# A change to a kernel

A Trainium2 kernel in raw Bass. Each change is traced through the code before it is run; then its result is given, and at the end why.

## The inputs

From the reference program:

~~~python
kernel_name = 'mk_xattn_ffn_d1_seqx_r4_8a6e81'
~~~

The reference program's inputs, by name, type and shape:

~~~text
x: float32 [16, 256, 256]
ctx_768: float32 [16, 77, 192]
L0_xattn_Wq: float32 [256, 512]
L0_xattn_Wk: float32 [192, 512]
L0_xattn_Wv: float32 [192, 512]
L0_xattn_Wo: float32 [512, 256]
L0_xattn_bo: float32 [256]
L0_ffn_wqkv: float32 [2, 256, 1536]
L0_ffn_q_scale: float32 [2, 64]
L0_ffn_k_scale: float32 [2, 64]
L0_ffn_wo: float32 [2, 512, 256]
L0_ffn_ln_g: float32 [2, 256]
L0_ffn_ln_b: float32 [2, 256]
L0_ffn_w1: float32 [2, 256, 1364]
L0_ffn_b1: float32 [2, 1364]
L0_ffn_w2: float32 [2, 682, 256]
L0_ffn_b2: float32 [2, 256]
~~~

## The kernel

This version passes the check below. Parts that the changes do not touch are left out, as marked.

~~~python
from contextlib import ExitStack
import numpy as np
import concourse.bass as bass
from concourse import mybir
F32 = mybir.dt.float32
F32R = mybir.dt.float32r
BF16 = mybir.dt.bfloat16
ALU = mybir.AluOpType
ACT = mybir.ActivationFunctionType
AX = mybir.AxisListType
P = 128
SEQS, T, D = 16, 256, 256
NT = T // P
KC = D // P
HEADS, DH = 8, 64
INNER = HEADS * DH
IC = INNER // P
CTX, CD = 77, 192
LAYERS = 2
ITEMS = LAYERS * SEQS
HID = int(D * 4 * 2 / 3)
FC = -(-HID // P)
TAIL = HID - (FC - 1) * P
TAIL_G = 64
# ... lines 25 to 31 left out
UNITS = 6
# ... lines 33 to 35 left out
def rope_tables():
    half = np.arange(0, DH, 2, dtype=np.float32)
    freq = np.arange(T, dtype=np.float32)[:, None] * (1.0 / 10000.0 ** (half / DH))[None, :]
    base = (half + 0.4 * DH) / (1.4 * DH)
# ... lines 40 to 44 left out
    out = np.empty((2, T, 2, DH), np.float32)
# ... lines 46 to 48 left out
    return np.ascontiguousarray(out.reshape(2, NT, P, 2, DH).transpose(2, 0, 1, 3, 4))
def masks():
    i, j = np.arange(P)[:, None], np.arange(P)[None, :]
    before = np.where(j < i, MASKED, 0.0)
    own = np.where(j > i, MASKED, 0.0)
    return np.concatenate([before, own, before, own, own, own, own, own], 1).astype(np.float32)
def at(n, per, k):
    if isinstance(n, int):
        return n * per + k
    i, c = n
    return i * (2 * per) + (c * per + k)
def of_parity(n):
    return 16 * (n // 2 + 1) if isinstance(n, int) else n[0] * 16 + 16 * (n[1] // 2 + 1)
def plus(n, d):
    return n + d if isinstance(n, int) else (n[0], n[1] + d)
def index(n):
    return n if isinstance(n, int) else n[0] * 2 + n[1]
def later(n):
    return not (isinstance(n, int) and n == 0)
def build(nc, x, ctx_in, xwq, xwk, xwv, xwo, xbo, wqkv, qsc, ksc, wo, lng, lnb, w1, b1, w2, b2, rope, mask, ident, out):
    ctx = ExitStack()
    with ctx:
        def sb(name, shape, dt=F32, where=ctx):
            return where.enter_context(nc.sbuf_tensor(name, shape, dt))
# ... lines 73 to 76 left out
        pb = ctx.enter_context(nc.psum_tensor("pb", [P, 8, 512], F32))
        id_f = sb("id_f", [P, P])
        id_b = sb("id_b", [P, P], BF16)
        mask_b = sb("mask_b", [P, 2, 512], BF16)
        half_neg = sb("half_neg", [P, 2 * HEADS])
        eps_t = sb("eps_t", [P, NT])
        cos_t = sb("cos_t", [P, LAYERS, NT, 2, DH])
        sin_t = sb("sin_t", [P, LAYERS, NT, 2, DH])
        b2_t = sb("b2_t", [P, LAYERS, D])
        bo_t = sb("bo_t", [P, D])
        b1_t = sb("b1_t", [P, LAYERS, 2, FC])
        lng_t = sb("lng_t", [P, LAYERS, KC])
        lnb_t = sb("lnb_t", [P, LAYERS, KC])
# ... lines 90 to 100 left out
        rope_raw = sb("rope_raw", [P, 2, NT, 2, DH], where=X)
        sc_t = sb("sc_t", [P, LAYERS, 2, 2, DH], where=X)
# ... lines 103 to 133 left out
        L = ctx.enter_context(ExitStack())
        x_cur = sb("x_cur", [P, NT, D], where=L)
        x_res = sb("x_res", [P, NT, D], where=L)
        x_orig = sb("x_orig", [P, NT, D], where=L)
# ... lines 138 to 144 left out
        qk_t = sb("qk_t", [P, 2, IC, T], where=L)
        v_t = sb("v_t", [P, 2, NT, INNER], where=L)
        p_t = sb("p_t", [P, 3, 512], where=L)
        pt_t = sb("pt_t", [P, 2, 512], where=L)
        s_nm = sb("s_nm", [P, UNITS, 4], where=L)
        s_sum = sb("s_sum", [P, UNITS, 4], where=L)
        s_inv = sb("s_inv", [P, UNITS, 4], where=L)
# ... lines 152 to 154 left out
        x1b = sb("x1b", [P, NT, D], where=L)
# ... lines 156 to 163 left out
        gl = sb("gl", [P, 2, T], where=L)
# ... lines 165 to 191 left out
        cur_load, res_load, orig_load, shift, x2_store = [sem(n) for n in (
            "cur_load", "res_load", "orig_load", "shift", "x2_store")]
        pe_xt, act_xhi, dve_xlo = sem("pe_xt"), sem("act_xhi"), sem("dve_xlo")
        pe_qkv, act_sq, act_v = sem("pe_qkv"), sem("act_sq"), sem("act_v")
        dve_ss, dve_cl, dve_rope = sem("dve_ss"), sem("dve_cl"), sem("dve_rope")
# ... lines 197 to 199 left out
        pe_pt, act_pt, pe_av, act_ohi, dve_olo = sem("pe_pt"), sem("act_pt"), sem("pe_av"), sem("act_ohi"), sem("dve_olo")
        pe_wo, dve_x1, pool_x1b, pool_x1o = sem("pe_wo"), sem("dve_x1"), sem("pool_x1b"), sem("pool_x1o")
        dve_bst, dve_bmv, pool_eps, pool_rst, dve_h = [sem(n) for n in ("dve_bst", "dve_bmv", "pool_eps", "pool_rst", "dve_h")]
        pe_ht, act_h, dve_hhi, dve_hlo = sem("pe_ht"), sem("act_h"), sem("dve_hhi"), sem("dve_hlo")
        pe_w1, act_gelu, dve_hg, dve_hghi, pool_hglo = [sem(n) for n in ("pe_w1", "act_gelu", "dve_hg", "dve_hghi", "pool_hglo")]
# ... lines 205 to 218 left out
        def x_roles(g):
            whole = isinstance(g, int)
            a = None if whole and g >= SEQS else g
            b = None if whole and not 1 <= g <= SEQS else plus(g, -1)
            d = None if whole and g < 2 else plus(g, -2)
            return a, b, d, (g if whole else g[1]) % 2
        def l_iterations(eng, run, between):
            for layer in range(LAYERS):
                first = layer * SEQS
                between(first)
                run(first)
                between(first + 1)
                run(first + 1)
                between(first + 2)
                peeled = 2 if layer else 4
                for g in range(first + 2, first + peeled):
                    run(g)
                ends = first + SEQS - (2 if layer else 0)
                with eng.Fori((first + peeled) // 2, ends // 2) as i:
                    for u in range(2):
                        run((i, u), layer)
            for g in range(ITEMS - 2, ITEMS + 2):
                run(g)
        def l_roles(g):
            a = g if not isinstance(g, int) or g < ITEMS else None
            b = plus(g, -1) if not isinstance(g, int) or 1 <= g <= ITEMS else None
# ... lines 245 to 250 stand in the diff
            return n // SEQS if isinstance(n, int) else layer
        def seq_of(n, layer):
            return n % SEQS if isinstance(n, int) else n[0] * 2 + (n[1] - layer * SEQS)
        def shifted(t):
            whole = t[:]
            return bass.AP(tensor=whole.tensor, offset=whole.offset, ap=[list(whole.ap[0]), [T + 1, KC], [1, T]])
        block = ctx.enter_context(nc.Block())
        @block.sync
        def _(sp):
            nonlocal CONSTS
            sp.dma_start(id_f[:], ident).then_inc(const_in, 16)
            sp.dma_start(raw_a[:, 0:KC * INNER].rearrange("p (c n) -> p c n", c=KC),
                         xwq.rearrange("(c p) n -> p c n", p=P)).then_inc(raw_a_in, 16)
            sp.dma_start(raw_a[:, KC * INNER:KC * INNER + IC * D].rearrange("p (c n) -> p c n", c=IC),
                         xwo.rearrange("(c p) n -> p c n", p=P)).then_inc(raw_a_in, 16)
            def load_x(n):
                par = (n if isinstance(n, int) else n[1]) % 2
                sp.dma_start(x_in[:, par], one(x_rows, index(n))).then_inc(x_load[par], 16)
                sp.dma_start(c_in[0:CTX, par, 0:CD],
                             ctx_in[bass.ds(index(n), 1)].rearrange("o s d -> s (o d)")).then_inc(c_load[par], 16)
            sp.wait_ge(zero_made, 1)
            load_x(0)
# ... lines 273 to 280 left out
            for layer in range(LAYERS):
                consts.append((b2_t[:, layer], b2[layer].partition_broadcast(P)))
                consts.append((b1_t[:, layer], b1[layer]))
# ... lines 284 to 305 left out
            def run_x(g):
# ... lines 307 to 312 left out
                if not isinstance(g, int) or g < SEQS - 2:
# ... lines 314 to 316 left out
                    load_x(plus(a, 2))
# ... lines 318 to 338 left out
            def run_l(g, layer=None):
                a, b, c, par = l_roles(g)
                if c is not None:
# ... lines 342 to 347 left out
                    if layer_of(c, layer) == LAYERS - 1:
                        sp.dma_start(x_orig[:], one(x1_dram, seq_of(c, layer))).then_inc(orig_load, 16)
                if a is not None and not (isinstance(a, int) and a == ITEMS - 1):
                    sp.wait_ge(pe_xt, at(a, 1, 1))
                    sp.dma_start(x_cur[:], one(y_dram, seq_of(plus(a, 1), layer))).then_inc(cur_load, 16)
                if c is not None:
                    sp.wait_ge(dve_x2, at(c, 1, 1))
                    dst = out_rows if layer_of(c, layer) == LAYERS - 1 else y_dram
# ... lines 356 to 378 left out
        def _(pe):
            def bank(b):
                return pb[:, b]
# ... lines 382 to 399 left out
            def x_scores(b, par, u):
# ... lines 401 to 406 left out
                for k in range(4):
                    r = odd * DH
                    mm = pe.matmul(pb[:, 2 + u % 2, k * P:k * P + CTX], xq_t[r:r + DH, par, k, t * P:t * P + P],
                                   xk_t[r:r + DH, par, k, :], start=True, stop=True)
# ... lines 411 to 418 left out
            def x_values(b, par, u):
# ... lines 420 to 423 left out
                for k in range(4):
                    h = 2 * k + odd
                    r, col = odd * DH, (k % 2) * T + t * P
                    mm = pe.matmul(pb[r:r + DH, 6 + k // 2, col:col + P], x_v[0:CTX, par, h * DH:h * DH + DH],
# ... lines 428 to 460 left out
            def run_x(g):
# ... lines 462 to 490 left out
                if a is not None and not (isinstance(a, int) and a == SEQS - 1):
                    x_turn(plus(a, 1), 1 - par)
# ... lines 493 to 501 left out
            def project(a, t, part):
                b = QKV_BANK[t, part]
                if part < 2 and b < 4 and later(a):
                    pe.wait_ge(act_qkt, at(plus(a, -1), 4, b + 1))
                if part == 2 and b == 2 and later(a):
                    pe.wait_ge(act_qkt, at(plus(a, -1), 4, 3))
                cols = slice(part * INNER, part * INNER + INNER)
                mm = split_product(bank(b), [(xt_hi[:, c * T + t * P:c * T + t * P + P],
                                              xt_lo[:, c * T + t * P:c * T + t * P + P],
                                              wqkv_hi[:, c, cols], wqkv_lo[:, c, cols]) for c in range(KC)], (True,))
                mm.then_inc(pe_qkv, 1)
            def turn_h(c):
                pe.wait_ge(dve_h, at(c, 1, 1))
                for k in range(KC):
                    for t in range(NT):
                        mm = pe.transpose(pb[:, 7, k * T + t * P:k * T + t * P + P], h_n[:, t, k * P:k * P + P], id_f[:])
                mm.then_inc(pe_ht, 1)
            def hidden(a, c, m):
                if m == 0:
                    pe.wait_ge(dve_hhi, at(c, 1, 1))
                    pe.wait_ge(dve_hlo, at(c, 1, 1))
                if m == 2 and a is not None:
                    pe.wait_ge(act_v, at(a, NT, NT))
                if m >= 3:
                    pe.wait_ge(dve_hg, at(c, FC, m - 2))
                for part in range(2 if m < FC - 1 else 1):
                    n = 2 * m + part
                    mm = split_product(pb[:, W1_BANK[m], part * T:part * T + T],
                                       [(w1_hi[:, k, n], w1_lo[:, k, n], h_hi[:, k], h_lo[:, k]) for k in range(KC)],
                                       (True,))
                mm.then_inc(pe_w1, 1)
            def scores(a, b, c, u):
# ... lines 534 to 551 stand in the diff
                pe.wait_ge(dve_pn, at(b, UNITS, u + 1))
                if u == 0 and a is not None:
                    pe.wait_ge(dve_rope, at(a, NT, 2))
                if u >= 2:
                    pe.wait_ge(act_pt, at(b, UNITS, u - 1))
                for k in range(4):
                    mm = pe.transpose(pb[:, 3 + u % 2, k * P:k * P + P], p_t[:, u % 3, k * P:k * P + P], id_f[:])
                mm.then_inc(pe_pt, 1)
            def weigh(a, b, c, par, u):
                pe.wait_ge(act_pt, at(b, UNITS, u + 1))
                if u == 0:
                    pe.wait_ge(act_v, at(b, NT, NT))
                    if c is not None:
                        pe.wait_ge(dve_hg, at(c, FC, FC))
                    elif a is not None:
                        pe.wait_ge(act_v, at(a, NT, NT))
                if u < 4:
                    for k, h in enumerate(heads_of(u)):
                        r, col = (h % 2) * DH, (h // 2 % 2) * T + P
                        for t in range(NT):
                            mm = pe.matmul(pb[r:r + DH, 5 + h // 4, col:col + P],
                                           v_t[:, par, t, h * DH:h * DH + DH],
                                           pt_t[:, u % 2, (2 * k + t) * P:(2 * k + t) * P + P],
                                           start=(t == 0), stop=(t == NT - 1))
                else:
                    for k, h in enumerate(heads_of(u)):
                        r, col = (h % 2) * DH, (h // 2 % 2) * T
                        mm = pe.matmul(pb[r:r + DH, 5 + h // 4, col:col + P], v_t[:, par, 0, h * DH:h * DH + DH],
                                       pt_t[:, u % 2, k * P:k * P + P], start=True, stop=True)
                mm.then_inc(pe_av, 1)
            def feed(c, n):
                t, k = n // FC, n % FC
                if n == 0:
                    pe.wait_ge(dve_hg, at(c, FC, FC))
                if t == 0:
                    pe.wait_ge(dve_hghi, at(c, FC, k + 1))
                    pe.wait_ge(pool_hglo, at(c, FC, k + 1))
                rows = slice(t * P, t * P + P)
                for j, (s, m) in enumerate(((hg_hi, w2_hi), (hg_hi, w2_lo), (hg_lo, w2_hi))):
                    mm = pe.matmul(pb[:, 7, t * D:t * D + D], s[:, k, rows], m[:, k],
                                   start=(k == 0 and j == 0), stop=(k == FC - 1 and j == 2))
                if n == NT * FC - 1:
                    mm.then_inc(pe_w2, 1)
            def run_l(g, layer=None):
                a, b, c, par = l_roles(g)
                if a is not None:
                    pe.wait_ge(act_xhi, at(a, 1, 1))
                    pe.wait_ge(dve_xlo, at(a, 1, 1))
                    for t in range(NT):
                        for part in range(2):
                            project(a, t, part)
                    for t in range(NT):
                        project(a, t, 2)
                if c is not None:
                    turn_h(c)
# ... lines 607 to 626 stand in the diff
                            pe.wait_ge(pool_qk, at(a, NT, NT))
                        if k == 2 and b is None:
                            pe.wait_ge(act_v, at(a, NT, 1))
                        for j in range(2):
                            for t in range(NT):
                                col = (2 * k + j) * P
                                mm = pe.transpose(pb[:, k, j * T + t * P:j * T + t * P + P],
                                                  r_cos[:, t, col:col + P], id_f[:])
                        mm.then_inc(pe_qkt, 1)
                    if not (isinstance(a, int) and a == ITEMS - 1):
                        turn_x(plus(a, 1))
                if b is not None:
                    pe.wait_ge(act_ohi, at(b, 2, 2))
                    pe.wait_ge(dve_olo, at(b, 2, 2))
                    if isinstance(b, int) and b == SEQS:
                        pe.wait_ge(w_lo, WEIGHT["wo1"])
                    if c is not None:
                        pe.wait_ge(dve_x2, at(c, 1, 1))
                    for t in range(NT):
                        rows = slice(t * P, t * P + P)
                        mm = split_product(pb[:, 7, t * D:t * D + D],
                                           [(o_hi[:, k, rows], o_lo[:, k, rows], wo_hi[:, k], wo_lo[:, k])
# ... lines 649 to 660 left out
        def _(act):
            def split_hi(name, src, dst):
                nc.scalar.activation(dst, src, ACT.Copy).then_inc(w_hi, 1)
# ... lines 664 to 666 left out
            def x_turned(a):
                act.wait_ge(x_tr, at(a, 1, 1))
                nc.scalar.activation(xn_hi[:].rearrange("p c t -> p (c t)"), pb[:, 0], ACT.Copy).then_inc(x_thi, 1)
                act.wait_ge(c_tr, at(a, 1, 1))
                nc.scalar.activation(c_t[:], pb[:, 1, 0:2 * P].rearrange("p (c n) -> p c n", c=2)[:, :, 0:CTX],
                                     ACT.Copy).then_inc(c_cp, 1)
            def x_exps(b, u):
                act.wait_ge(x_max, at(b, XUNITS, u + 1))
                if later(b):
                    act.wait_ge(x_ptr, at(plus(b, -1), XUNITS, u + 1))
                for k in range(4):
                    e = nc.scalar.activation(x_p[:, u, k, :], pb[:, 2 + u % 2, k * P:k * P + CTX], ACT.Exp,
                                             bias=x_nm[:, u, k:k + 1], scale=1.0, accum_out=x_sum[:, u, k:k + 1])
                e.then_inc(x_exp, 1)
            def x_probs_copy(b, u):
                act.wait_ge(x_ptr, at(b, XUNITS, u + 1))
                nc.scalar.activation(x_pt[0:CTX, u].rearrange("p k n -> p (k n)"), pb[0:CTX, u % 2],
                                     ACT.Copy).then_inc(x_ptc, 1)
            def run_x(g):
# ... lines 686 to 691 left out
                if a is not None:
                    for k in range(2):
                        act.wait_ge(x_pq, at(a, 2, k + 1))
                        nc.scalar.activation(xq_t[:, par, 2 * k:2 * k + 2].rearrange("p c t -> p (c t)"), pb[:, 4 + k],
                                             ACT.Copy, scale=DH ** -0.5).then_inc(x_cq, 1)
# ... lines 697 to 701 left out
                if a is not None:
                    act.wait_ge(x_pk, at(a, 1, 1))
                    nc.scalar.activation(xk_t[:, par], pb[:, 6].rearrange("p (c n) -> p c n", c=IC)[:, :, 0:CTX],
                                         ACT.Copy).then_inc(x_ck, 1)
                    act.wait_ge(x_pv, at(a, 1, 1))
                    nc.scalar.activation(x_v[0:CTX, par], pb[0:CTX, 7], ACT.Copy).then_inc(x_cv, 1)
                if b is not None:
                    x_probs_copy(b, 2)
                    x_probs_copy(b, 3)
                    act.wait_ge(x_av, at(b, XUNITS, XUNITS))
                    for k in range(2):
                        nc.scalar.activation(xo_hi_t[:, 2 * k:2 * k + 2].rearrange("p c t -> p (c t)"), pb[:, 6 + k],
                                             ACT.Copy).then_inc(x_ohi, 1)
                if a is not None and not (isinstance(a, int) and a == SEQS - 1):
                    x_turned(plus(a, 1))
                if isinstance(g, int) and g == 0:
                    act.wait_ge(raw_b_in, 32)
                    split_hi("wo0", raw_b[:, 0:IC * D].rearrange("p (c n) -> p c n", c=IC), wo_hi[:])
                    split_hi("w20", raw_b[:, IC * D:].rearrange("p (c n) -> p c n", c=FC), w2_hi[:])
                if isinstance(g, int) and g == SEQS - 1:
                    act.wait_ge(raw_a_in, 48)
                    split_hi("qkv0", raw_a[:].rearrange("p (c n) -> p c n", c=KC), wqkv_hi[:])
                if isinstance(g, int) and g == SEQS + 1:
                    act.wait_ge(raw_a_in, 64)
                    split_hi("w10", raw_a[:, 0:KC * W1C * P].rearrange("p (c m n) -> p c m n", c=KC, n=P), w1_hi[:])
            x_iterations(act, run_x)
            act.wait_ge(stage_l, 1)
            act.wait_ge(zero_made, 2)
            def x_hi(n):
# ... lines 731 to 736 stand in the diff
                act.wait_ge(dve_max, at(b, UNITS, j + 1))
# ... lines 738 to 744 stand in the diff
                a, b, c, par = l_roles(g)
                if a is not None:
                    for t in range(NT):
                        act.wait_ge(pe_qkv, at(a, 6, 2 * t + 2))
                        if later(a):
                            act.wait_ge(pool_qk, at(plus(a, -1), NT, t + 1))
                        nc.scalar.activation(r_sin[:, t].rearrange("p (j n) -> p j n", j=2), pb[:, 3 * t:3 * t + 2],
                                             ACT.Square).then_inc(act_sq, 1)
                if a is not None:
                    for t in range(NT):
                        act.wait_ge(pe_qkv, at(a, 6, 5 + t))
                        nc.scalar.activation(v_t[:, par, t], pb[:, 2 + 3 * t], ACT.Copy).then_inc(act_v, 1)
                if c is not None:
                    act.wait_ge(pe_ht, at(c, 1, 1))
                    ly = layer_of(c, layer)
                    for k in range(KC):
                        nc.scalar.activation(h_f[:, k], pb[:, 7, k * T:k * T + T], ACT.Identity,
                                             bias=lnb_t[:, ly, k:k + 1], scale=lng_t[:, ly, k:k + 1]).then_inc(act_h, 1)
# ... lines 763 to 790 stand in the diff
                                             ACT.Copy).then_inc(act_ohi, 1)
                if a is not None:
                    for k in range(4):
                        act.wait_ge(pe_qkt, at(a, 4, k + 1))
                        nc.scalar.activation(qk_t[:, k // 2, 2 * (k % 2):2 * (k % 2) + 2].rearrange("p c t -> p (c t)"),
                                             pb[:, k], ACT.Copy).then_inc(act_qkt, 1)
                    if not (isinstance(a, int) and a == ITEMS - 1):
                        x_hi(plus(a, 1))
            def between(g):
                if g == 0:
                    x_hi(0)
                elif g == SEQS:
                    act.wait_ge(raw_a_in, 80)
                    act.wait_ge(pe_qkv, 6 * SEQS)
                    split_hi("qkv1", raw_a[:].rearrange("p (c n) -> p c n", c=KC), wqkv_hi[:])
                elif g == SEQS + 1:
                    act.wait_ge(raw_b_in, 64)
                    act.wait_ge(pe_wo, SEQS)
                    split_hi("wo1", raw_b[:, 0:IC * D].rearrange("p (c n) -> p c n", c=IC), wo_hi[:])
                elif g == SEQS + 2:
                    act.wait_ge(pe_w2, SEQS)
                    split_hi("w21", raw_b[:, IC * D:].rearrange("p (c n) -> p c n", c=FC), w2_hi[:])
                    act.wait_ge(raw_a_in, 96)
                    act.wait_ge(pe_w1, FC * SEQS)
# ... lines 815 to 817 left out
        def _(dve):
# ... lines 819 to 833 left out
            def x_normed(a, par):
                dve.wait_ge(x_rst, at(a, 1, 1))
                dve.wait_ge(x_bmv, at(a, 1, 1))
                if later(a):
                    dve.wait_ge(x_tr, at(plus(a, -1), 1, 1))
# ... lines 839 to 860 left out
            def run_x(g):
# ... lines 862 to 872 left out
                if d is not None:
                    dve.wait_ge(x_wo, at(d, 1, 1))
                    dve.wait_ge(x_bias, at(d, 1, 1))
                    if later(d):
                        dve.wait_ge(x1_store, at(plus(d, -1), 16, 16))
                    nc.vector.tensor_tensor(x1_x[:].rearrange("p t d -> p (t d)"), pb[:, 1],
                                            x_b[:, par].rearrange("p t d -> p (t d)"), ALU.add).then_inc(x_res1, 1)
# ... lines 880 to 884 left out
                if ahead:
                    x_stats(plus(a, 1), 1 - par)
# ... lines 887 to 889 left out
                if d is not None:
                    dve.wait_ge(y_rst, at(d, 1, 1))
                    dve.wait_ge(y_bmv, at(d, 1, 1))
                    if later(d):
                        dve.wait_ge(y_store, at(plus(d, -1), 16, 16))
# ... lines 895 to 900 left out
                if ahead:
                    x_normed(plus(a, 1), 1 - par)
# ... lines 903 to 909 left out
                if ahead:
                    x_turned_lo(plus(a, 1))
                if isinstance(g, int) and g == 0:
                    dve.wait_ge(const_in, CONSTS)
                    nc.vector.tensor_copy(id_b[:], id_f[:]).then_inc(const_made, 1)
                    nc.vector.tensor_copy(mask_b[:], mask_raw[:]).then_inc(const_made, 1)
                    for layer in range(LAYERS):
                        for j, tab in enumerate((cos_t, sin_t)):
                            nc.vector.tensor_tensor(
                                tab[:, layer].rearrange("p t j d -> p t (j d)"),
                                rope_raw[:, j].rearrange("p t j d -> p t (j d)"),
                                sc_t[:, layer, j].rearrange("p j d -> p (j d)").unsqueeze(1).broadcast_to([P, NT, 2 * DH]),
# ... lines 922 to 936 left out
            def residual(c):
                dve.wait_ge(pe_wo, at(c, 1, 1))
                dve.wait_ge(res_load, at(c, 16, 16))
                if later(c):
                    dve.wait_ge(pool_x1b, at(plus(c, -1), 1, 1))
                nc.vector.tensor_tensor(x1[:, :, 0:3:2], pb[:, 7].rearrange("p (t c n) -> p t c n", t=NT, c=KC),
                                        x_res[:].rearrange("p t (c n) -> p t c n", c=KC), ALU.add).then_inc(dve_x1, 1)
            def stats_h(c):
                dve.wait_ge(shift, at(c, 48, 48))
                for t in range(NT):
                    e = nc.vector.bn_stats(l_st[:, t], x1[:, t, 0:2].rearrange("p c n -> p (c n)"))
                e.then_inc(dve_bst, 1)
                aggregate(l_mv, l_st, dve_bst, dve_bmv, c)
            def norm_h(c):
                dve.wait_ge(pool_rst, at(c, 1, 1))
                dve.wait_ge(dve_bmv, at(c, 1, 1))
                for t in range(NT):
                    e = nc.vector.tensor_scalar(h_n[:, t], x1[:, t, 0:2].rearrange("p c n -> p (c n)"), l_mv[:, t, 0:1],
                                                l_rs[:, t:t + 1], ALU.subtract, ALU.mult)
                e.then_inc(dve_h, 1)
            def split_h(c):
                dve.wait_ge(act_h, at(c, KC, KC))
                flat = lambda t: t[:].rearrange("p c t -> p (c t)")
                nc.vector.tensor_copy(flat(h_hi), flat(h_f)).then_inc(dve_hhi, 1)
                dve.wait_ge(dve_hhi, at(c, 1, 1))
                nc.vector.tensor_tensor(flat(h_lo), flat(h_f), flat(h_hi).bitcast(F32), ALU.subtract).then_inc(dve_hlo, 1)
            def squares(a, t):
                dve.wait_ge(act_sq, at(a, NT, t + 1))
                nc.vector.tensor_reduce(n_sq[:, t], r_sin[:, t].rearrange("p (h d) -> p h d", d=DH), AX.X,
# ... lines 966 to 971 stand in the diff
                    cos_t[:, ly, t].unsqueeze(2).broadcast_to([P, 2, HEADS, DH]), ALU.mult)
            def rotate_sin(a, t, layer):
                ly = layer_of(a, layer)
                dve.wait_ge(dve_ss, at(a, NT, t + 1))
                nc.vector.tensor_scalar(n_cl[:, t], n_sq[:, t], NORM_MIN_SQ, None, ALU.max).then_inc(dve_cl, 1)
                half = DH // 2
                qk = pb[:, 3 * t:3 * t + 2].rearrange("p j (h d) -> p j h d", d=DH)
                for s in range(2):
                    o = r_sin[:, t].rearrange("p (j h d) -> p j h d", j=2, d=DH)[:, :, :, s * half:s * half + half]
                    i = qk[:, :, :, half - s * half:DH - s * half]
                    w = sin_t[:, ly, t, :, s * half:s * half + half].unsqueeze(2).broadcast_to([P, 2, HEADS, half])
                    e = nc.vector.tensor_tensor(o, i, w, ALU.mult)
                e.then_inc(dve_rope, 1)
# ... lines 985 to 991 stand in the diff
                dve.wait_ge(act_exp, at(b, UNITS, u + 1))
                nc.vector.reciprocal(s_inv[:, u, 0:heads], s_sum[:, u, 0:heads]).then_inc(dve_rec, 1)
                dve.wait_ge(dve_rec, at(b, UNITS, u + 1))
                pu = p_t[:, u % 3].rearrange("p (k n) -> p k n", k=heads)
                nc.vector.tensor_tensor(pu, pu, s_inv[:, u, 0:heads].unsqueeze(2).broadcast_to(
                    [P, heads, 512 // heads]), ALU.mult).then_inc(dve_pn, 1)
            def gate(c, m, layer):
                ly = layer_of(c, layer)
                rows = P if m < FC - 1 else TAIL
                dve.wait_ge(act_gelu, at(c, FC, m + 1))
                if m == 0 and later(c):
                    dve.wait_ge(pool_hglo, at(plus(c, -1), FC, FC))
                nc.vector.scalar_tensor_tensor(out=hg[0:rows, m], in0=pb[0:rows, W1_BANK[m], 0:T],
                                               scalar=b1_t[0:rows, ly, 0, m:m + 1], in1=gl[0:rows, m % 2],
                                               op0=ALU.add, op1=ALU.mult).then_inc(dve_hg, 1)
            def gate_hi(c, m):
                rows = P if m < FC - 1 else TAIL
                dve.wait_ge(dve_hg, at(c, FC, m + 1))
                nc.vector.tensor_copy(hg_hi[0:rows, m], hg[0:rows, m]).then_inc(dve_hghi, 1)
            def run_l(g, layer=None):
                a, b, c, par = l_roles(g)
# ... lines 1013 to 1028 stand in the diff
                    split_h(c)
                if b is not None:
# ... lines 1031 to 1036 stand in the diff
                    if b is not None and m < 3:
                        norm_probs(b, m)
                    if c is not None and m < FC:
                        gate(c, m, layer)
                    if c is not None and m >= 1:
                        gate_hi(c, m - 1)
                if b is not None:
                    for j in range(3, UNITS + 1):
                        if j < UNITS:
                            maxes(b, j)
                        if j >= 4:
                            norm_probs(b, j - 1)
                if c is not None:
                    dve.wait_ge(pe_w2, at(c, 1, 1))
                    if layer_of(c, layer) == LAYERS - 1:
                        dve.wait_ge(pool_x1o, at(plus(c, -SEQS), 1, 1))
                    else:
                        dve.wait_ge(pool_x1b, at(c, 1, 1))
                    if not isinstance(c, int) or c >= 2:
                        dve.wait_ge(x2_store, at(plus(c, -2), 16, 16))
                    nc.vector.tensor_tensor(x2[:, par].rearrange("p t d -> p (t d)"), pb[:, 7],
                                            x1b[:].rearrange("p t d -> p (t d)"), ALU.add).then_inc(dve_x2, 1)
                if b is not None:
# ... lines 1060 to 1064 left out
                if a is not None and not (isinstance(a, int) and a == ITEMS - 1):
                    x_lo(plus(a, 1))
            def between(g):
                if g == 0:
                    dve.wait_ge(const_made, 2 + 2 * LAYERS)
# ... lines 1070 to 1080 left out
        def _(pool):
# ... lines 1082 to 1084 left out
            def deviation(var, eps_out, out, n, s_in, s_in_v, s_eps, s_out):
                pool.wait_ge(s_in, s_in_v)
                nc.gpsimd.tensor_tensor(eps_out, var, eps_t[:], ALU.add).then_inc(s_eps, 1)
                pool.wait_ge(s_eps, at(n, 1, 1))
                nc.gpsimd.tensor_tensor(out, eps_out, half_neg[:, 0:NT], ALU.pow).then_inc(s_out, 1)
            def x_bias_rows(a, par):
                pool.wait_ge(x_load[par], of_parity(a))
                nc.gpsimd.tensor_tensor(x_b[:, par], x_in[:, par], bo_t[:].unsqueeze(1).broadcast_to([P, NT, D]),
                                        ALU.add).then_inc(x_bias, 1)
            def run_x(g):
# ... lines 1095 to 1103 left out
                if ahead:
                    n = plus(a, 1)
                    deviation(x_mv[:, 0, :, 1], x_ve[:, 0], x_rs[:, 0], n, x_bmv, at(n, 1, 1), x_eps, x_rst)
                if d is not None and not (isinstance(d, int) and d >= SEQS - 2):
                    x_bias_rows(plus(d, 2), par)
# ... lines 1109 to 1115 left out
            def inverse_norms(a, t):
                pool.wait_ge(dve_cl, at(a, NT, t + 1))
                nc.gpsimd.tensor_tensor(n_inv[:, t], n_cl[:, t], half_neg[:], ALU.pow).then_inc(pool_inv, 1)
            def norm_qk(a, t):
                pool.wait_ge(dve_rope, at(a, NT, t + 1))
                nc.gpsimd.tensor_tensor(r_cos[:, t], r_cos[:, t], r_sin[:, t], ALU.add).then_inc(pool_sum, 1)
                pool.wait_ge(pool_inv, at(a, NT, t + 1))
                pool.wait_ge(pool_sum, at(a, NT, t + 1))
                rows = r_cos[:, t].rearrange("p (h d) -> p h d", d=DH)
                nc.gpsimd.tensor_tensor(rows, rows, n_inv[:, t].unsqueeze(2).broadcast_to([P, 2 * HEADS, DH]),
                                        ALU.mult).then_inc(pool_qk, 1)
            def run_l(g, layer=None):
                a, b, c, par = l_roles(g)
                if c is not None:
                    ly = layer_of(c, layer)
                    pool.wait_ge(dve_x1, at(c, 1, 1))
                    if later(c):
                        pool.wait_ge(dve_x2, at(plus(c, -1), 1, 1))
                    nc.gpsimd.tensor_tensor(x1b[:].rearrange("p t (c n) -> p t c n", c=KC), x1[:, :, 0:3:2],
                                            b2_t[:, ly].rearrange("p (c n) -> p c n", c=KC).unsqueeze(1).broadcast_to(
                                                [P, NT, KC, P]), ALU.add).then_inc(pool_x1b, 1)
                    deviation(l_mv[:, :, 1], l_ve[:], l_rs[:], c, dve_bmv, at(c, 1, 1), pool_eps, pool_rst)
# ... lines 1138 to 1155 stand in the diff
           L0_ffn_k_scale, L0_ffn_wo, L0_ffn_ln_g, L0_ffn_ln_b, L0_ffn_w1, L0_ffn_b1, L0_ffn_w2, L0_ffn_b2):
    import concourse.bacc as bacc
    from concourse.bass_utils import run_bass_kernel_spmd
    def rows_padded(w, rows):
        w = np.asarray(w)
        p = np.zeros(w.shape[:-2] + (rows,) + w.shape[-1:], w.dtype)
        p[..., :w.shape[-2], :] = w
        return p
    w1 = np.asarray(L0_ffn_w1)
    b1 = np.asarray(L0_ffn_b1)
    w1_p = np.zeros((LAYERS, D, W1C, P), w1.dtype)
    b1_p = np.zeros((LAYERS, P, 2, FC), b1.dtype)
    for m in range(FC):
        n = P if m < FC - 1 else TAIL
        for part in range(2):
            src = slice(part * HID + m * P, part * HID + m * P + n)
            chunk, to = (2 * m + part, 0) if m < FC - 1 else (W1C - 1, part * TAIL_G)
            w1_p[:, :, chunk, to:to + n] = w1[:, :, src]
            b1_p[:, to:to + n, part, m] = b1[:, src]
    by_channel = lambda v: np.ascontiguousarray(np.asarray(v).reshape(LAYERS, KC, P).transpose(0, 2, 1))
    arrays = {
        "x": np.asarray(x), "ctx": np.asarray(ctx_768),
# ... lines 1178 to 1181 left out
        "w1": w1_p.reshape(LAYERS, D, W1C * P), "b1": b1_p,
# ... lines 1183 to 1194 left out
~~~

## The check

Each version is built for the chip and then run in the instruction-level simulator with its race detector on. The run must end, and the outputs must be finite and agree with the reference within bounds. A version can fail by a data race, a semaphore race, a deadlock, NaN or inf, wrong values, a read of memory that it has not written, or a refusal by the build. The simulator fills memory that was never written with NaN and refuses most reads of bytes that still belong to an earlier tile. The race detector takes semaphore waits and drains, with what follows from them, as order. Queue order serves between TensorE's matmuls and transposes, except in the row-tile case below; on another engine it does not order a compute instruction's write after an earlier compute instruction's read, whatever the distance. It also counts as data races, when nothing orders them, two engines on one PSUM bank and 32-partition quadrant, reads included; two matmuls from different row tiles of one tiling mode into one bank and quadrant; and two Pool instructions in which different Q7 cores both read or both write the same 16 partitions, the cores being counted from each operand's start partition. A wait on an engine's compute instruction covers its earlier compute instructions. Most reads of SBUF or PSUM bytes last written under another tensor's name are refused, padding included.

## Change 1, to the kernel above

~~~diff
--- before.py
+++ after.py
@@ -245,6 +245,7 @@
             c = plus(g, -2) if not isinstance(g, int) or g >= 2 else None
             return a, b, c, (g if isinstance(g, int) else g[1]) % 2
         W1_BANK = [6, 7, 5, 6, 7, 5]
+        S_BANK = [2, 0, 1, 2, 0, 1]
         def heads_of(u):
             return range(u // 2 * 4 + u % 2, u // 2 * 4 + 4, 2) if u < 4 else range(u % 2, HEADS, 2)
         def layer_of(n, layer):
@@ -534,18 +535,18 @@
                 if u == 0:
                     pe.wait_ge(act_qkt, at(b, 4, 4))
                     if a is not None:
-                        pe.wait_ge(dve_rope, at(a, NT, 1))
-                if u == 2 and a is not None:
-                    pe.wait_ge(act_v, at(a, NT, 1))
+                        pe.wait_ge(act_v, at(a, NT, 1))
+                if u == 1 and a is not None:
+                    pe.wait_ge(dve_rope, at(a, NT, 1))
                 if u >= 3:
                     pe.wait_ge(act_exp, at(b, UNITS, u - 2))
                 win1 = u < 4
-                pe.matmul(bank(u % 3), id_b[:], mask_b[:, 0 if win1 else 1], start=True, stop=False, skip_group_check=True)
+                pe.matmul(bank(S_BANK[u]), id_b[:], mask_b[:, 0 if win1 else 1], start=True, stop=False, skip_group_check=True)
                 keys = T if win1 else P
                 for k, h in enumerate(heads_of(u)):
                     ch, r = h // 2, (h % 2) * DH
                     q_cols = slice(P, T) if win1 else slice(0, P)
-                    mm = pe.matmul(pb[:, u % 3, k * keys:k * keys + keys], qk_t[r:r + DH, 0, ch, q_cols],
+                    mm = pe.matmul(pb[:, S_BANK[u], k * keys:k * keys + keys], qk_t[r:r + DH, 0, ch, q_cols],
                                    qk_t[r:r + DH, 1, ch, 0:keys], start=False, stop=True, skip_group_check=True)
                 mm.then_inc(pe_s, 1)
             def turn_p(a, b, u):
@@ -607,20 +608,27 @@
                 if b is not None:
                     for u in range(3):
                         scores(a, b, c, u)
-                if c is not None:
-                    for m in range(FC):
+                for m in range(FC):
+                    if b is not None and m in (3, 4):
+                        turn_p(a, b, m - 3)
+                    if c is not None:
                         hidden(a, c, m)
-                for j in range(UNITS + 2):
+                if b is not None:
+                    scores(a, b, c, 3)
+                    turn_p(a, b, 2)
+                    scores(a, b, c, 4)
+                    scores(a, b, c, 5)
+                for j in range(UNITS):
+                    if c is not None:
+                        feed(c, 2 * j)
+                        feed(c, 2 * j + 1)
                     if b is not None:
-                        if j < 3:
-                            scores(a, b, c, j + 3)
-                        if j < UNITS:
+                        if j >= 3:
                             turn_p(a, b, j)
-                    if c is not None and 2 <= j:
-                        feed(c, 2 * j - 4)
-                        feed(c, 2 * j - 3)
-                    if b is not None and j >= 2:
-                        weigh(a, b, c, 1 - par, j - 2)
+                        if j != 3:
+                            weigh(a, b, c, 1 - par, j - (j > 3))
+                if b is not None:
+                    weigh(a, b, c, 1 - par, 5)
                 if a is not None:
                     for k in range(4):
                         if k == 0:
@@ -731,6 +739,23 @@
                 act.wait_ge(pe_xt, at(n, 1, 1))
                 dst = shifted(xt_hi)
                 nc.scalar.activation(dst, pb[:, 4].rearrange("p (c t) -> p c t", c=KC), ACT.Copy).then_inc(act_xhi, 1)
+            def gelu(c, m, layer):
+                ly = layer_of(c, layer)
+                act.wait_ge(pe_w1, at(c, FC, m + 1))
+                if m >= 2 or later(c):
+                    act.wait_ge(dve_hg, at(c, FC, m - 1))
+                w = W1_BANK[m]
+                if m < FC - 1:
+                    e = nc.scalar.activation(gl[:, m % 2], pb[:, w, T:2 * T], ACT.Gelu, bias=b1_t[:, ly, 1, m:m + 1])
+                else:
+                    e = nc.scalar.activation(gl[0:TAIL, m % 2], pb[TAIL_G:TAIL_G + TAIL, w, 0:T], ACT.Gelu,
+                                             bias=b1_t[TAIL_G:TAIL_G + TAIL, ly, 1, m:m + 1])
+                e.then_inc(act_gelu, 1)
+            def probs_copy(b, u):
+                act.wait_ge(pe_pt, at(b, UNITS, u + 1))
+                if u >= 2 or later(b):
+                    act.wait_ge(pe_av, at(b, UNITS, u - 1))
+                nc.scalar.activation(pt_t[:, u % 2], pb[:, 3 + u % 2], ACT.Copy).then_inc(act_pt, 1)
             def exps(b, j):
                 heads = 2 if j < 4 else 4
                 keys = 512 // heads
@@ -738,7 +763,8 @@
                 if j >= 3 or later(b):
                     act.wait_ge(pe_pt, at(b, UNITS, j - 2))
                 for k in range(heads):
-                    e = nc.scalar.activation(p_t[:, j % 3, k * keys:k * keys + keys], pb[:, j % 3, k * keys:k * keys + keys],
+                    e = nc.scalar.activation(p_t[:, j % 3, k * keys:k * keys + keys],
+                                             pb[:, S_BANK[j], k * keys:k * keys + keys],
                                              ACT.Exp, bias=s_nm[:, j, k:k + 1], scale=1.0, accum_out=s_sum[:, j, k:k + 1])
                 e.then_inc(act_exp, 1)
             def run_l(g, layer=None):
@@ -763,28 +789,18 @@
                 if b is not None:
                     for u in range(3):
                         exps(b, u)
-                if c is not None:
-                    ly = layer_of(c, layer)
-                    for m in range(FC):
-                        act.wait_ge(pe_w1, at(c, FC, m + 1))
-                        if m >= 2 or later(c):
-                            act.wait_ge(dve_hg, at(c, FC, m - 1))
-                        w = W1_BANK[m]
-                        if m < FC - 1:
-                            e = nc.scalar.activation(gl[:, m % 2], pb[:, w, T:2 * T], ACT.Gelu,
-                                                     bias=b1_t[:, ly, 1, m:m + 1])
-                        else:
-                            e = nc.scalar.activation(gl[0:TAIL, m % 2], pb[TAIL_G:TAIL_G + TAIL, w, 0:T], ACT.Gelu,
-                                                     bias=b1_t[TAIL_G:TAIL_G + TAIL, ly, 1, m:m + 1])
-                        e.then_inc(act_gelu, 1)
-                if b is not None:
-                    for j in range(UNITS):
-                        if j < 3:
-                            exps(b, j + 3)
-                        act.wait_ge(pe_pt, at(b, UNITS, j + 1))
-                        if j >= 2 or later(b):
-                            act.wait_ge(pe_av, at(b, UNITS, j - 1))
-                        nc.scalar.activation(pt_t[:, j % 2], pb[:, 3 + j % 2], ACT.Copy).then_inc(act_pt, 1)
+                for m in range(FC):
+                    if b is not None and m in (3, 4):
+                        probs_copy(b, m - 3)
+                    if c is not None:
+                        gelu(c, m, layer)
+                if b is not None:
+                    exps(b, 3)
+                    probs_copy(b, 2)
+                    for u in range(4, UNITS):
+                        exps(b, u)
+                    for u in range(3, UNITS):
+                        probs_copy(b, u)
                     act.wait_ge(pe_av, at(b, UNITS, UNITS))
                     for k in range(2):
                         nc.scalar.activation(o_hi[:, 2 * k:2 * k + 2].rearrange("p c t -> p (c t)"), pb[:, 5 + k],
@@ -966,6 +982,7 @@
                                         ALU.add).then_inc(dve_ss, 1)
             def rotate_cos(a, t, layer):
                 ly = layer_of(a, layer)
+                dve.wait_ge(act_sq, at(a, NT, t + 1))
                 nc.vector.tensor_tensor(
                     r_cos[:, t].rearrange("p (j h d) -> p j h d", j=2, d=DH),
                     pb[:, 3 * t:3 * t + 2].rearrange("p j (h d) -> p j h d", d=DH),
@@ -985,7 +1002,7 @@
             def maxes(b, j):
                 heads = 2 if j < 4 else 4
                 dve.wait_ge(pe_s, at(b, UNITS, j + 1))
-                nc.vector.tensor_reduce(s_nm[:, j, 0:heads], pb[:, j % 3].rearrange("p (k n) -> p k n", k=heads),
+                nc.vector.tensor_reduce(s_nm[:, j, 0:heads], pb[:, S_BANK[j]].rearrange("p (k n) -> p k n", k=heads),
                                         AX.X, ALU.max, negate=True).then_inc(dve_max, 1)
             def norm_probs(b, u):
                 heads = 2 if u < 4 else 4
@@ -1013,16 +1030,15 @@
                 if c is not None:
                     residual(c)
                 if a is not None:
+                    rotate_cos(a, 0, layer)
+                if c is not None:
+                    stats_h(c)
+                if a is not None:
                     squares(a, 0)
                 if c is not None:
-                    stats_h(c)
-                if a is not None:
-                    rotate_cos(a, 0, layer)
-                if c is not None:
                     norm_h(c)
                 if a is not None:
                     rotate_sin(a, 0, layer)
-                    squares(a, 1)
                 if b is not None:
                     maxes(b, 0)
                 if c is not None:
@@ -1031,6 +1047,7 @@
                     maxes(b, 1)
                     maxes(b, 2)
                 if a is not None:
+                    squares(a, 1)
                     rotate_cos(a, 1, layer)
                     rotate_sin(a, 1, layer)
                 for m in range(FC + 1):
@@ -1138,18 +1155,18 @@
                 if a is not None:
                     inverse_norms(a, 0)
                     norm_qk(a, 0)
-                    inverse_norms(a, 1)
                 if c is not None:
-                    if ly == LAYERS - 1:
-                        pool.wait_ge(pool_x1b, at(c, 1, 1))
-                        pool.wait_ge(orig_load, at(plus(c, -SEQS), 16, 16))
-                        nc.gpsimd.tensor_tensor(x1b[:], x1b[:], x_orig[:], ALU.add).then_inc(pool_x1o, 1)
                     for m in range(FC):
                         rows = P if m < FC - 1 else TAIL
                         pool.wait_ge(dve_hghi, at(c, FC, m + 1))
                         nc.gpsimd.tensor_tensor(hg_lo[0:rows, m], hg[0:rows, m], hg_hi[0:rows, m].bitcast(F32),
                                                 ALU.subtract).then_inc(pool_hglo, 1)
-                if a is not None:
+                    if ly == LAYERS - 1:
+                        pool.wait_ge(pool_x1b, at(c, 1, 1))
+                        pool.wait_ge(orig_load, at(plus(c, -SEQS), 16, 16))
+                        nc.gpsimd.tensor_tensor(x1b[:], x1b[:], x_orig[:], ALU.add).then_inc(pool_x1o, 1)
+                if a is not None:
+                    inverse_norms(a, 1)
                     norm_qk(a, 1)
             l_iterations(pool, run_l, lambda g: None)
 def kernel(x, ctx_768, L0_xattn_Wq, L0_xattn_Wk, L0_xattn_Wv, L0_xattn_Wo, L0_xattn_bo, L0_ffn_wqkv, L0_ffn_q_scale,
~~~

### Trace

**1. Inventory, in diff order.**
- `S_BANK = [2, 0, 1, 2, 0, 1]` is a new table.
- PE `scores`: score banks move from `u % 3` to `S_BANK[u]`. The `act_v` wait moves from u=2 to u=0, and `dve_rope` 1 from u=0 to u=1.
- PE `run_l`: T0 and T1 (`turn_p`) enter the `hidden` loop, then S3 (`scores` 3), T2, S4, S5. Feeds (F), T3..T5 and `weigh` (W) follow in a new order.
- ACT: `gelu` and `probs_copy` (C) become functions. `exps` (E) uses `S_BANK`, and the order changes.
- DVE: `rotate_cos` gains an `act_sq` wait and moves before `squares(a, 0)`. `maxes` uses `S_BANK`. `squares(a, 1)` moves after `maxes(b, 2)`.
- Pool: `hg_lo` moves before `pool_x1o`; `inverse_norms(a, 1)` moves to the end.

**2. Score banks against the projections.** ACT reads q/k from `pb[:, 3 * t:3 * t + 2]`: banks 0,1 for t=0 and 3,4 for t=1. V is read from `pb[:, 2 + 3 * t]`: banks 2 and 5. Can S0 overwrite V in bank 2? S0 waits for `act_v` at(a,2,1), which comes after the bank 2 copy. S1 writes bank 0 after `dve_rope` at(a,2,1). That increment follows both t=0 rotations, and `rotate_sin` waits for `dve_ss`, hence `act_sq`. All bank 0,1 readers are finished. S2 in bank 1 follows S1 on the PE queue. At g=1 (a=1, b=0) the values are `act_v` 3 and `dve_rope` 3. With a None there is no projection, and S0 waits for `act_qkt` at(b,4,4), covering the copies out of banks 0 to 3.

**3. Score bank reuse.** S3 returns to bank 2 after `act_exp` 1, S4 to bank 0 after 2, S5 to bank 1 after 3. The pairs (0,3), (1,4), (2,5) match `S_BANK`. Each E waits for `dve_max`, so DVE and ACT do not read one bank together. Within a unit all heads have one parity, hence one row tile. The other parity reaches the same bank only after the exp wait. PSUM needs guards by bank and quadrant, as the Trainium skill's PSUM page says, and these waits are per bank. At the iteration's end the transposes write banks 0..3. W5 waited for `act_pt` 6, and ACT issues C5 after E3..E5, so those reads are covered.

**4. S_BANK users.** Mask matmul, score matmul, `maxes` and `exps` all index `S_BANK`. No `% 3` is left on a PSUM bank; `p_t[:, j % 3]` remains an SBUF slot and agrees in `norm_probs` and `turn_p`.

**5. First half: does PE, ACT and DVE progress?** H0..H2 run, then T0 waits for `dve_pn` 1 and `dve_rope` at(a,2,2). DVE issues `squares(a,1)`, both rotations and `norm_probs(0)` before gate 0, and the latter needs only E0, issued before the gelus. T0 completes. H3 needs `dve_hg` 1; gate 0 needs gelu 0 and H0. ACT at m=3 runs C0, satisfied by T0, then gelu 3. T1 before H4 needs `dve_pn` 2, at DVE m=1 behind gate 0 only. C1 then gelu 4 needs `dve_hg` 3: gate 2, whose gelu 2 was issued earlier. H5 needs `dve_hg` 3. No cycle. With c None (g=1) T0, T1, C0 and C1 still occur; with b None (g=33) H0..H5 and gelus alone occur.

**6. Second half.** PE: S3, T2, S4, S5, F0 F1 W0, F2 F3 W1, F4 F5 W2, F6 F7 T3, F8 F9 T4 W3, F10 F11 T5 W4, W5. ACT: E3, C2, E4, E5, C3, C4, C5. C2 waits for `pe_av` 1, that is W0. Could W0 be stuck behind work requiring C2? T2 needs `act_pt` 1 (C0); S4 and S5 need exps 2 and 3; W0 needs C0 and all gates. None needs C2. W2 needs C2, after W0. T3 needs `dve_pn` 4 from E3, and `act_pt` 2. C3 needs T3 and W1. T4 needs `act_pt` 3; C4 needs T4 and W2; W3 needs C3. T5 needs `act_pt` 4; C5 needs T5 and W3; W4 needs C4; W5 needs C5. Closed without a cycle. DVE's `maxes` 3..5 need only S3..S5.

**7. Slots in that order.** E3 overwrites `p_t` slot 0 after `pe_pt` 1, E4 slot 1 after 2, E5 slot 2 after 3. T4 reuses bank 3 after C2 and T5 bank 4 after C3. C2 overwrites `pt_t` slot 0 after W0; C3 slot 1 after W1. C0 of the next item waits for at(b,6,-1), the previous W4, and C1 for the previous W5. `UNITS` trips emit feeds 0..11, exactly NT*FC = 12. `weigh(j - (j > 3))` gives 0,1,2 then 3,4, with 5 last: each once.

**8. Accumulation in bank 7.** F0..F11 accumulate there, with T3 and T4 in banks 3,4 and W0..W3 in banks 5,6 between them. Those clear bits only in their own banks. F0 waits for `dve_hg` 6, so W1 bank 7 has been read. W0 waits for the same, freeing banks 5 and 6. T0 and T1 fall between whole `hidden` calls, not inside a group.

**9. T0 and T1 in banks 3,4.** Is DVE still rotating t=1? T0 waits for `dve_rope` 2, after the later `squares(a, 1)`; ACT's square was finished before `dve_ss` 2. If a is None, `act_qkt` 4 and the previous `act_pt` 6 cover these banks.

**10. DVE reordering.** `rotate_cos(a, 0)` no longer follows `squares`. Its own wait `act_sq` at(a,2,1) supplies two orders. ACT has left banks 0,1. That square waited for `pe_qkv`, issued after the previous item's `r_cos` transposes, and for `pool_qk` of the previous item. Writing `r_cos[:, 0]` is therefore ordered after PE and Pool. `rotate_sin` overwrites `r_sin` after `dve_ss`, so its in-place reuse is ordered behind the reduction. Meanwhile ACT may square t=1 in banks 3,4 or copy V in banks 2,5: different banks. `n_sq[:, 1]` is rewritten behind `act_sq` 2, whose `pool_qk` chain covers its former DVE reader. `stats_h` retains its `shift` wait, and its result retains `dve_bst`.

**11. DVE progress before PE scores.** `norm_h` sits behind `squares(a,0)`, which needs projections issued before `turn_h`. `maxes(b,0)` sits before `split_h`, but S0..S2 precede H0 on PE and need only V, `rotate_sin(a,0)` and earlier copies. ACT reaches `act_v` before its `pe_ht` wait. No loop.

**12. Pool.** `hg_lo` m waits for `dve_hghi`; F0..F5 wait for both. `hg_lo` sits behind `norm_qk(a,0)`, whose `dve_rope` 1 precedes the gates. `pool_x1o` follows, with its `pool_x1b` wait, and DVE's x2 waits for `pool_x1o` in the last layer. The lines around SP's `x_orig` load are left out; its printed consumer still waits for `orig_load`. `inverse_norms(a,1)` writes `n_inv` after `dve_cl` 2, whose chain includes the previous `pool_qk` 2, so the earlier read is finished. `norm_qk(a,1)` keeps `pool_inv` and `pool_sum`, and PE waits for `pool_qk` 2 before transposing. Operands start at partition 0, so each Q7 core keeps its own partitions.

**13. Legality and layer boundary.** The new functions retain operands, shapes and engines; `gelu` defines its own `ly`. At g=18, `pe_w1` 96 and `pe_w2` 16 are met by items 0..15, through run 17. The increment totals per item are unchanged: 6 `pe_w1`, 6 `pe_pt`, 6 `pe_av`.

**14. Weighing.** No printed line yields a fault. The riskiest access is S0 into bank 2 while V(t=0) is drained, closed by `pe.wait_ge(act_v, at(a, NT, 1))`. Next is the early `rotate_cos`, closed by its new `act_sq` wait; the C2/W0 dependence is acyclic. The forecast is that the version passes.

Verdict before the run: it passes the check (chance of passing: 90 in 100).

### Result

The version passed the check.

## Why change 1 passed

A near version failed with a data race:

~~~text
PsumBankConflict: PSUM bank conflict (core 0): Activation READ(pb) and the earlier DVE READ(pb) both use PSUM bank 0, partitions 0-31, and nothing orders them: the earlier instruction is DVE instruction #462 and engine Activation is only synchronized with DVE instructions through #461.
Prior Instruction I-7224 : DVE TensorTensor wait:S[pe_qkv]>=2 out=[dt.float32@r_cos_set:[[2048, 128], [1, 1024]]] in=[dt.float32@pb_set:[[4096, 128], [1, 1024]], dt.float32@cos_t_set:[[512, 128], [64, 2], [0, 8], [1, 64]]] op=AluOpType.mult 
[cut]
~~~

From that version to this one:

~~~diff
--- before.py
+++ after.py
@@ -983,5 +983,5 @@
             def rotate_cos(a, t, layer):
                 ly = layer_of(a, layer)
-                dve.wait_ge(pe_qkv, at(a, 6, 2 * t + 2))
+                dve.wait_ge(act_sq, at(a, NT, t + 1))
                 nc.vector.tensor_tensor(
                     r_cos[:, t].rearrange("p (j h d) -> p j h d", j=2, d=DH),
~~~

The easiest place to break is DVE's first rotation. The change moves `rotate_cos(a, 0, layer)` ahead of `squares(a, 0)`, and the `act_sq` wait inside `squares` used to stand before it. Without that wait, DVE would read `pb[:, 3 * t:3 * t + 2]` (banks 0 and 1 for t=0) while ACT's `ACT.Square` reads the same banks.

The added `dve.wait_ge(act_sq, at(a, NT, t + 1))` keeps it right. The Square completes first, and since it itself waited for `pe_qkv`, the projection is covered too. It also waited for the previous item's `pool_qk`.

The near version waited on `pe_qkv` there. Its message shows DVE I-7224, `wait:S[pe_qkv]>=2`, writing `r_cos` from `pb`, against an Activation read of bank 0, partitions 0-31, with nothing ordering them. The Activation side is cut; it is likely the t=0 Square, which waits for the same `pe_qkv` value 2. The rule comes from the check as given, two engines on one PSUM bank and quadrant, reads included. The Trainium skill's PSUM page says the same of the chip, where ScalarE and VectorE reads collide.

The moved score banks hold as well: S0 waits for `act_v` before bank 2, S1 for `dve_rope` before bank 0, and S3 to S5 for the exps of the same bank.

The trace in hindsight. Step 10 decided it: it found that `rotate_cos(a, 0)` no longer follows `squares` and that its own `act_sq` wait leaves ACT out of banks 0 and 1. The near version's message confirms that this is the order that matters. Steps 2 and 3 close the bank remap, and steps 5 to 7 the new queue order; recounted, `dve_hg`, `act_pt`, `pe_av` and the 12 feeds agree with the code. The pass settles, for the simulator, the doubt in step 12 about `x_orig`, whose SP load is partly in left-out lines. It says nothing about a chip run, which is not run.

To carry over. When a PSUM read on DVE is moved ahead of the instruction whose wait ordered it after ACT's read of the same bank, check that it carries its own wait on ACT; a wait on the TensorE producer alone leaves the two reads unordered.
